# A change to a kernel

A Trainium2 kernel in raw Bass. Each change is traced through the code before it is run; then its result is given, and at the end why.

## The inputs

From the reference program:

~~~python
kernel_name = 'mk_conv_attn_hybrid_d2_conv_nhwc128_r4_65f8a1'
~~~

The reference program's inputs, by name, type and shape:

~~~text
x: float32 [8, 16, 16, 32]
L0_conv_w_in: float32 [32, 32]
L0_conv_b_in: float32 [32]
L0_conv_dw_w: float32 [3, 3, 1, 32]
L0_conv_dw_b: float32 [32]
L0_conv_ln_g: float32 [32]
L0_conv_ln_b: float32 [32]
L0_conv_w_off: float32 [32, 144]
L0_conv_b_off: float32 [144]
L0_conv_w_msk: float32 [32, 72]
L0_conv_b_msk: float32 [72]
L0_conv_w_out: float32 [32, 32]
L0_conv_b_out: float32 [32]
L1_ffn_router_w: float32 [32, 8]
L1_ffn_router_b: float32 [8]
L1_ffn_expert_w: float32 [8, 32, 32]
L1_ffn_expert_b: float32 [8, 32]
~~~

## The kernel

This version passes the check below. Parts that the changes do not touch are left out, as marked.

~~~python
from contextlib import ExitStack
import concourse.bass as bass
from concourse import mybir
F32 = mybir.dt.float32
I32 = mybir.dt.int32
ALU = mybir.AluOpType
ACT = mybir.ActivationFunctionType
AX = mybir.AxisListType.X
NI, H, W, C = 8, 16, 16, 32
P = NI * H
G, GC = 8, 4
K = 3
NP = K * K
NOFF, NMSK = 2 * NP * G, NP * G
NPROJ = NOFF + NMSK
PAD = 2 * NI
D = K
TW = 2 * K - 1
NX = 4
CHUNKS = tuple((x0, NX) for x0 in range(0, W, NX))
NCH = len(CHUNKS)
NJ = W * G
SLOTS = 3
PADY = K - 1
HP = H + 2 * PADY
VECTOR_PAIRS = ((0, 0), (0, 1), (1, 0), (0, 2), (1, 1), (1, 2))
POOL_PAIRS = ((2, 0), (2, 1), (2, 2))
PAIRS_OF_ROW = (((0, 0),), ((0, 1), (1, 0)), ((0, 2), (2, 0), (1, 1)), ((2, 1), (1, 2)), ((2, 2),))
PIECES = (((0, 2), (2, 5)), ((0, 5),), ((0, 5),), ((0, 5),), ((0, 2), (2, 4), (4, 5)))
HALVES = 2
GA = 2
GI = NI // GA
GT = GI * HALVES
NT = NI * HALVES
NE = 8
GN_EPS, CONV_EPS, LN_EPS = 1e-5, 1e-6, 1e-5
SCORE_BOUND = float(C)
LOG_EXP = "natural_log_exp_and_others"
OUT_OF_RACE = -1e30
WARM = {"start": 5, "group sums": 5, "squares": 4, "normalised": 1, "hats": 26, "layer norm": 0,
        "projection weights": 1, "token norm": 12, "lnT": 2, "second norm": 3,
        "second norm, last group": 6, "ln2T": 2}
def bcast(ap, dim, n):
    shape = list(ap.shape)
    return ap.unsqueeze(dim).to_broadcast(shape[:dim] + [n] + shape[dim:])
def hybrid_block(nc, a, out):
    with ExitStack() as ctx:
        def sb(name, shape, dt=F32):
            return ctx.enter_context(nc.sbuf_tensor(name, shape, dt))
        def sem(name):
            return ctx.enter_context(nc.semaphore(name))
# ... lines 52 to 65 left out
        ident = wide_ident[:, PAD:PAD + P]
# ... lines 67 to 100 left out
        images = sb("images", [P, TW, GC, HP, NI])
        image = images[:, K - 1, :, PADY:PADY + H, :].rearrange("p c y n -> p c (y n)")
        x_proj = sb("x_proj", [P, W * C])
# ... lines 104 to 110 left out
        den = sb("den", [P, W * G])
        rden = sb("rden", [P, W * G])
        prob = sb("prob", [P, NP, NJ])
        absoff = sb("absoff", [P, 2 * NP, NJ])
        over_all = sb("over_all", [P, 1])
        flag = sb("flag", [1, 1], I32)
        hat = sb("hat", [P, 2 * NP, D, NJ])
# ... lines 118 to 134 left out
        taps = image_flat[:, 0:SLOTS * TW * GC * P].rearrange("p (k t c j) -> p k t c j", k=SLOTS, t=TW, c=GC)
# ... lines 136 to 149 left out
        def late_part(i):
            return late[:, i * NT * C:(i + 1) * NT * C]
# ... lines 152 to 164 left out
            "p (a n h e c) -> p a n h e c", a=GA, n=GI, h=HALVES, e=NE)
        moe = late_part(3).rearrange("p (a n h c) -> p a n h c", a=GA, n=GI, h=HALVES)
        result = late_part(4).rearrange("p (a n h c) -> p a n h c", a=GA, n=GI, h=HALVES)
        ps = ctx.enter_context(nc.psum_tensor("ps", [P, 8, 512], F32))
        image_dram = nc.dram_tensor("image_dram", [P, W * C], F32).ap()
        x_in, vec_in, ln_in, w_in_in, b_in_in, proj_in, tok_in, late_in, img_stored, img_spread, img_in, stored = (
            sem(n) for n in ("x_in", "vec_in", "ln_in", "w_in_in", "b_in_in", "proj_in", "tok_in", "late_in",
                             "img_stored", "img_spread", "img_in", "stored"))
        pool_step, step, act_step = sem("pool_step"), sem("step"), sem("act_step")
        ones_ready, consts, conv_w_ready, w_in_ready, proj_w_ready, x_tok_ready, late_ready, my_made, den_ready, pool_weighted, middle_ready, edges_ready, tok2_ready, pair_summed = (
            sem(n) for n in ("ones_ready", "consts", "conv_w_ready", "w_in_ready", "proj_w_ready", "x_tok_ready", "late_ready",
                             "my_made", "den_ready", "pool_weighted", "middle_ready", "edges_ready", "tok2_ready", "pair_summed"))
        (xT_done, vec_T, ln_T, x_mean, x_var, conv_done, x_proj_done, conv_T, proj_done, coef_done, image_T, flag_sum,
         taps_used, samp_T, conv_out, lnT_done, scores_done, pv_done, att_done, ln2T_done, logits_done,
         gateT_done, experts_done, residual_done) = (
            sem(n) for n in ("xT_done", "vec_T", "ln_T", "x_mean", "x_var", "conv_done", "x_proj_done", "conv_T",
                             "proj_done", "coef_done", "image_T", "flag_sum", "taps_used", "samp_T", "conv_out",
                             "lnT_done", "scores_done", "pv_done", "att_done", "ln2T_done", "logits_done", "gateT_done",
                             "experts_done", "residual_done"))
        (tap_cols_ready, vec_cols_ready, ln_cols_ready, gn_rstd_ready, conv_squared, conv_rstd_ready, x_proj_ready, lower_ready, gT_ready, probs_ready, abs_ready,
         my_ready, over_ready, sampT_ready, tok_squared, tok_rstd_ready, exp_done, attT_ready, ln2T_ready,
         tok2_squared, tok2_rstd_ready, gap_exp, gateT_ready) = (
            sem(n) for n in ("tap_cols_ready", "vec_cols_ready", "ln_cols_ready", "gn_rstd_ready", "conv_squared", "conv_rstd_ready", "x_proj_ready", "lower_ready",
                             "gT_ready", "probs_ready", "abs_ready", "my_ready", "over_ready", "sampT_ready",
                             "tok_squared", "tok_rstd_ready", "exp_done", "attT_ready", "ln2T_ready",
                             "tok2_squared", "tok2_rstd_ready", "gap_exp", "gateT_ready"))
        (centring_ready, chan_mean_ready, x_summed, x_segments, x_normed, conv_summed, conv_normed,
         logits_read, upper_ready, last_hats, first_my, rden_ready, vector_weighted, image_ready, flag_ready, taps_ready, far_done, samp_ready, sampT_copied, tok_centred, tok_summed, tok_normed, lnT_ready, att_ready,
         tok2_centred, tok2_summed, tok2_normed, gap_ready, gate_ready, gated_ready, result_ready) = (
            sem(n) for n in ("centring_ready", "chan_mean_ready", "x_summed", "x_segments", "x_normed",
                             "conv_summed", "conv_normed", "logits_read", "upper_ready", "last_hats", "first_my", "rden_ready", "vector_weighted", "image_ready",
                             "flag_ready", "taps_ready", "far_done", "samp_ready", "sampT_copied", "tok_centred", "tok_summed",
                             "tok_normed", "lnT_ready", "att_ready", "tok2_centred", "tok2_summed", "tok2_normed", "gap_ready",
                             "gate_ready", "gated_ready", "result_ready"))
        block = ctx.enter_context(nc.Block())
        def pbank(b, n=512, at=0):
            return ps[:, b, at:at + n]
        proj_ps = ps[:, :, :].rearrange("p b (t j) -> p (b t) j", t=2)
        CHUNK_SLOT = (12, 8, 4, 0)
        COEF = (0, 2)
        MY = (4, 5)
        SAMPLED, SPARE = 6, 7
        CONV_OUT = PV = 3
        SCORE = (3, 4, 5, 6, 7, 0, 2, 1)
        EXPERT = (7, 0, 5, 6)
        def columns_of(ch):
            x0, nx = CHUNKS[ch]
            return slice(x0 * G, (x0 + nx) * G)
        def offsets_of(ch):
            slot = CHUNK_SLOT[ch]
            return proj_ps[:, slot:slot + NX, 0:NOFF].rearrange("p x (s g) -> p x s g", g=G)
        def hats_of(ch, d):
            return hat[:, :, d, columns_of(ch)].rearrange("p s (x g) -> p x s g", g=G)
        def my_bank(i):
            return pbank(MY[i % 2], K * NJ).rearrange("p (k j) -> p k j", k=K)
        def y_weights(engine, ky, dy, dst):
            return engine.tensor_tensor(dst, prob[:, ky:NP:K, :], hat[:, NP + ky:2 * NP:K, dy, :], ALU.mult)
        def x_weights(engine, ky, dy, rows):
            return engine.tensor_tensor(prod[:, ky, dy].rearrange("p (k d) j -> p k d j", d=D), bcast(rows, 2, D),
                                        hat[:, ky:NP:K, :, :], ALU.mult)
        def coef_rows(ty, t0, t1):
            b = COEF[ty % len(COEF)]
            return ps[:, b:b + 2, :].rearrange("p b j -> p (b j)")[:, t0 * P:t1 * P]
        def pieces_ready(ty, piece):
            return sum(len(p) for p in PIECES[:ty]) + piece + 1
        sampled = pbank(SAMPLED, GC * NJ).rearrange("p (c j) -> p j c", c=GC)
        def tokens_of(t, ga, side):
            return t.rearrange("n y (b s h) c -> s (y b) n (h c)", s=2, h=HALVES)[side, :, ga * GI:(ga + 1) * GI, :]
        def on_chip(buf, ga, side):
            return buf[64 * side:64 * side + 64, ga, :, :, :].rearrange("p n h c -> p n (h c)")
        @block.sync
        def _(sp):
# ... lines 237 to 256 left out
            sp.dma_start(router_b_row[:, :], a["router_b"].unsqueeze(0)).then_inc(late_in, 16)
            sp.wait_ge(image_ready, 1)
            for tx in (0, 1, 3, 4):
                lo, hi = max(0, G * (K - 1 - tx)), min(P, P + G * (K - 1 - tx))
                shift = G * (tx - (K - 1))
                sp.dma_start(images[lo:hi, tx, :, :, :], images[lo + shift:hi + shift, K - 1, :, :, :]).then_inc(img_in, 16)
            sp.wait_ge(flag_ready, 1)
            far = sp.value_load(flag[0:1, 0:1], min_val=0, max_val=1)
            with sp.If(far > 0):
# ... lines 266 to 280 left out
        def _(g):
            count = [0]
            def then(ins):
                count[0] += 1
                ins.then_inc(pool_step, 1)
                g.wait_ge(pool_step, count[0])
            def where(view, pattern, base, mult, op, fill):
                return g.affine_select(out=view, in_=view, compare_op=op, fill=fill, base=base,
                                       pattern=pattern, channel_multiplier=mult)
            g.memset(ones[:, :], 1.0).then_inc(ones_ready, 1)
            then(g.memset(wide_ident[:, :], 0.0))
            where(wide_ident[:, :], [[-1, P + 2 * PAD]], PAD, 1, ALU.not_equal, 1.0).then_inc(consts, 1)
            g.memset(eps[:, 0:1], GN_EPS)
            g.memset(eps[:, 1:2], CONV_EPS)
            g.memset(neg_bound[:, :], -SCORE_BOUND)
            g.memset(minus_one[:, :], -1.0)
            g.memset(tap_cols[:, :, :], 0.0).then_inc(consts, 1)
            g.memset(xnT[:, :, 0, :], 0.0)
            g.memset(xnT[:, :, H + 1, :], 0.0).then_inc(consts, 1)
            then(g.memset(quad_mask[:, :], 1.0))
            then(where(quad_mask[:, :], [[-32, 4]], 0, 1, ALU.is_ge, 0.0))
# ... lines 302 to 304 left out
            g.tensor_tensor(conv_w[:, :, :, :].rearrange("p d o c -> p (d o) c"),
                            bcast(tap_cols[:, :, :].rearrange("p d o -> p (d o)"), 2, C),
                            bcast(centring[:, :], 1, 6 * K), ALU.mult).then_inc(conv_w_ready, 1)
            g.wait_ge(w_in_in, 16)
            g.tensor_tensor(w_in_bd[:, :, :, :], bcast(w_in4[:, :].rearrange("p (g c) -> p c g", c=GC), 2, 4),
                            quad_mask[:, :].unsqueeze(1).unsqueeze(3).to_broadcast([P, GC, 4, G]),
                            ALU.mult).then_inc(w_in_ready, 1)
            then(g.memset(gT[:, 5, :], 0.0))
            g.memset(gT[96:97, :, :], 1.0).then_inc(consts, 1)
            g.wait_ge(consts, 4)
            then(g.tensor_tensor(proj_mask[:, :], quad_mask[0:97, 0:3],
                                 quad_mask[0:97, 3:4].to_broadcast([97, 3]), ALU.add))
            g.wait_ge(proj_in, 4 * 16)
            for q in range(3):
                g.tensor_scalar(proj_w[:, q, 0:NOFF].rearrange("p (t s g) -> p t s g", t=2, g=G),
                                proj_raw[:, 0:NOFF].rearrange("p (g s t) -> p t s g", g=G, t=2),
                                proj_mask[:, q:q + 1], None, ALU.mult)
                ins = g.tensor_scalar(proj_w[:, q, NOFF:NPROJ].rearrange("p (s g) -> p s g", g=G),
                                      proj_raw[:, NOFF:NPROJ].rearrange("p (g s) -> p s g", g=G),
                                      proj_mask[:, q:q + 1], None, ALU.mult)
            ins.then_inc(proj_w_ready, 1)
            g.memset(images[:, K - 1, :, 0:PADY, :], 0.0)
            then(g.memset(images[:, K - 1, :, PADY + H:HP, :], 0.0))
            then(g.memset(images[0:32, 0:2, :, :, :], 0.0))
            g.memset(images[96:128, 3:5, :, :, :], 0.0).then_inc(edges_ready, 1)
            g.wait_ge(edges_ready, 1)
            g.wait_ge(tok_in, 5 * 16)
            xt = x_tok[:, :, :, :, :].rearrange("p a n h c -> p (a n h) c")
            g.tensor_tensor(xt, xt, bcast(b_out_all[:, :], 1, NT), ALU.add).then_inc(x_tok_ready, 1)
            g.wait_ge(late_in, 8 * 16)
            g.tensor_tensor(w_out_bd[:, :, :], bcast(w_out4[:, :], 1, 4), bcast(quad_mask[:, :], 2, C),
                            ALU.mult).then_inc(late_ready, 1)
            g.tensor_tensor(router_bd[:, :, :], bcast(router4[:, :], 1, 4), bcast(quad_mask[:, :], 2, NE),
                            ALU.mult).then_inc(late_ready, 1)
            then(g.memset(tile_mask[:, :], 1.0))
            then(where(tile_mask[:, :], [[-NE, GT]], 0, 1, ALU.is_ge, 0.0))
            then(where(tile_mask[:, :], [[NE, GT]], NE - 1, -1, ALU.is_ge, 0.0))
            g.tensor_tensor(expert_b_bd[:, :, :], bcast(expert_b8[:, :], 1, GT),
                            bcast(tile_mask[:, :], 2, C), ALU.mult).then_inc(late_ready, 1)
            g.iota(priority[:, :], [[-1, NE]], base=NE, channel_multiplier=0,
                   allow_small_or_imprecise_dtypes=True)
# ... lines 346 to 348 left out
            g.iota(coord_ky[:, :], [[0, K], [1, K]], base=-1, channel_multiplier=0,
                   allow_small_or_imprecise_dtypes=True)
            g.iota(part_no[:, :], [[0, 1]], base=0, channel_multiplier=1)
            g.iota(pixel_no[:, :], [[1, W]], base=0, channel_multiplier=0,
                   allow_small_or_imprecise_dtypes=True).then_inc(late_ready, 1)
            for ch in range(NCH - 1):
                j = columns_of(ch)
                g.wait_ge(abs_ready, ch + 1)
                g.tensor_scalar(hat[:, :, 1, j], absoff[:, :, j], -1.0, 1.0, ALU.mult, ALU.add).then_inc(middle_ready, 1)
            g.wait_ge(probs_ready, NCH)
            g.wait_ge(lower_ready, NCH)
            g.wait_ge(upper_ready, NCH)
            g.wait_ge(last_hats, 1)
            g.wait_ge(middle_ready, NCH - 1)
            def rows_for_vector(*numbers):
                for i in numbers:
                    y_weights(g, *VECTOR_PAIRS[i], my[:, VECTOR_PAIRS[i][0], VECTOR_PAIRS[i][1]]).then_inc(my_made, 1)
            def own_pair(i):
                ky, dy = POOL_PAIRS[i]
                then(y_weights(g, ky, dy, my[:, ky, dy]))
                x_weights(g, ky, dy, my[:, ky, dy]).then_inc(pool_weighted, 1)
            g.wait_ge(first_my, 1)
            rows_for_vector(1, 2, 3, 4)
            own_pair(0)
# ... lines 373 to 377 left out
            then(g.tensor_tensor(gen_x[:, 0, :], gen_x[:, 0, :], gen_x[:, 1, :], ALU.add))
            g.tensor_tensor(den[:, :], gen_x[:, 0, :], prob[:, 8, :], ALU.add).then_inc(den_ready, 1)
            for ga in range(GA):
                g.wait_ge(att_ready, ga + 1)
                t = slice(ga * GT, (ga + 1) * GT)
                g.tensor_tensor(tok2[:, t, :], att[:, t, :], tok[:, t, :], ALU.add).then_inc(tok2_ready, 1)
            for pair in range(GA * GI // 2 - 1):
                ga, q = pair // 2, pair % 2 * 2
# ... lines 386 to 389 left out
                g.tensor_tensor(moe[:, ga, q:q + 2, :, :].rearrange("p q h c -> p (q h) c"), x[:, :, 0:C], x[:, :, C:2 * C],
                                ALU.add).then_inc(pair_summed, 1)
        @block.tensor
        def _(pe):
            def keep_warm(bank, n):
                for _ in range(n):
                    pe.matmul(pbank(bank, P), ident, ident, start=True, stop=True)
            pe.wait_ge(consts, 1)
            keep_warm(7, WARM["start"])
            pe.wait_ge(x_in, 2 * 16)
# ... lines 400 to 403 left out
            pe.transpose(pbank(1, NP + 1), vec_rows[:, :, :].rearrange("r q c -> r (q c)"),
                         ident[0:NP + 1, 0:NP + 1]).then_inc(vec_T, 1)
            keep_warm(7, WARM["group sums"])
            def over_segments(at, even, odd):
                mean = chan_mean[:, :, :].rearrange("p q c -> p (q c)")
                pe.matmul(pbank(0, NI, at), mean, even, start=True, stop=False)
                return pe.matmul(pbank(0, NI, at), mean, odd, start=False, stop=True)
# ... lines 411 to 432 left out
            pe.wait_ge(ln_in, 2 * 16)
            pe.transpose(pbank(5, 2), ln_rows[:, :, :].rearrange("r q c -> r (q c)"), ident[0:2, 0:2]).then_inc(ln_T, 1)
            pe.wait_ge(ones_ready, 1)
            pe.wait_ge(w_in_ready, 1)
            for c in range(GC):
                for b in range(4):
# ... lines 439 to 441 left out
            keep_warm(7, WARM["layer norm"])
            pe.wait_ge(conv_normed, 1)
            for t in range(6):
                n = min(3, W - 3 * t) * C
# ... lines 446 to 449 left out
            keep_warm(7, WARM["projection weights"])
            pe.wait_ge(proj_w_ready, 1)
            for ch, (x0, nx) in enumerate(CHUNKS):
                pe.wait_ge(gT_ready, (1, 2, 2, 3)[ch])
                if ch == 2:
                    pe.wait_ge(image_ready, 1)
                for i in range(nx):
                    x = x0 + i
                    ins = pe.matmul(proj_ps[:, CHUNK_SLOT[ch] + i, 0:NPROJ], gT[:, x // 3, :],
                                    proj_w[:, x % 3, :], start=True, stop=True)
                ins.then_inc(proj_done, 1)
            def add_weights(ty):
                if ty >= len(COEF):
                    pe.wait_ge(taps_ready, pieces_ready(ty - len(COEF), len(PIECES[ty - len(COEF)]) - 1))
                first = [True, True]
                for ky, dy in PAIRS_OF_ROW[ty]:
                    if (ky, dy) in VECTOR_PAIRS:
                        pe.wait_ge(vector_weighted, VECTOR_PAIRS.index((ky, dy)) + 1)
                    else:
                        pe.wait_ge(pool_weighted, POOL_PAIRS.index((ky, dy)) + 1)
                    for kx in range(K):
                        for dx in range(D):
                            tx = kx + dx
                            ins = pe.matmul(coef_rows(ty, tx, tx + 1), prod[:, ky, dy, kx * D + dx, :], ident,
                                            start=first[tx // 4], stop=((ky, dy) == PAIRS_OF_ROW[ty][-1] and kx == min(K - 1, tx)),
                                            is_transpose=True, skip_group_check=True)
                            first[tx // 4] = False
                ins.then_inc(coef_done, 1)
            def add_taps(ty):
                for piece, (t0, t1) in enumerate(PIECES[ty]):
                    pe.wait_ge(taps_ready, pieces_ready(ty, piece))
                    for tx in range(t0, t1):
                        for c in range(GC):
                            ins = pe.matmul(pbank(SAMPLED, NJ, c * NJ), taps[:, ty % SLOTS, tx, c, :], ident,
                                            start=(ty == 0 and tx == 0 and c == 0),
                                            stop=(ty == TW - 1 and tx == TW - 1), is_transpose=True,
                                            skip_group_check=True)
                ins.then_inc(taps_used, 1)
            pe.wait_ge(upper_ready, 1)
            pe.wait_ge(lower_ready, 1)
            keep_warm(SPARE, WARM["hats"])
            add_weights(0)
            add_weights(1)
            add_taps(0)
            add_weights(2)
            pe.wait_ge(over_ready, 1)
            pe.matmul(ps[0:1, SPARE, 0:1], over_all[:, :], ones[:, 0:1], start=True, stop=True).then_inc(flag_sum, 1)
            add_taps(1)
            add_weights(3)
            add_weights(4)
            add_taps(2)
            pe.wait_ge(flag_ready, 1)
            for c in range(GC):
                ins = pe.transpose(pbank(SPARE, P, c * P), image[:, c, :], ident)
            ins.then_inc(image_T, 1)
            add_taps(3)
            add_taps(4)
            pe.wait_ge(x_proj_ready, 1)
            for half, bank in enumerate((SPARE, 0)):
                pe.wait_ge(samp_ready, half + 1)
                for b in range(2):
                    ins = pe.transpose(pbank(bank, P, b * P),
                                       samp[:, (2 * half + b) * 4 * G:(2 * half + b + 1) * 4 * G, :].rearrange("p j c -> p (j c)"), ident)
                ins.then_inc(samp_T, 1)
            pe.wait_ge(late_ready, 1)
            pe.wait_ge(sampT_ready, 1)
            pe.wait_ge(sampT_copied, 1)
            for ga in range(GA):
                for side in range(2):
# ... lines 519 to 524 left out
            def channels_first(bank, src, ga):
                for h in range(HALVES):
                    i = ga * GT + h * GI
                    t = pe.transpose(pbank(bank, P, h * P), src[:, i:i + GI, :], ident)
                return t
            def scores(ga):
                for h in range(HALVES):
                    for q in range(GI):
                        ins = pe.matmul(pbank(SCORE[ga * GI + q], 2 * P, h * 2 * P), lnT[q * C:(q + 1) * C, ga, h, :],
                                        lnT[q * C:(q + 1) * C, ga, :, :], start=True, stop=True)
                        if h == HALVES - 1:
                            ins.then_inc(scores_done, 1)
            def weighted(ga):
                pe.wait_ge(exp_done, (ga + 1) * GI)
                for h in range(HALVES):
                    for q in range(GI):
                        ins = pe.matmul(ps[q * C:(q + 1) * C, PV + ga, 0:HALVES * P], tok_ln[:, ga * GT + h * GI + q, :],
                                        probs[:, ga * GI + q, h, :], start=(h == 0), stop=(h == HALVES - 1))
                ins.then_inc(pv_done, 1)
            def att_to_tokens(ga):
                pe.wait_ge(attT_ready, ga + 1)
                for h in range(HALVES):
                    ins = pe.transpose(pbank(PV + ga, P, (HALVES + h) * P), attT[:, ga, h * P:(h + 1) * P], ident)
                ins.then_inc(att_done, 1)
            def router_bias():
                pe.matmul(pbank(1, GT * NE), ones[0:1, :], bcast(router_b_row[:, :], 1, GT), start=True,
                          stop=False, skip_group_check=True)
            def router(ga):
                pe.wait_ge(ln2T_ready, ga + 1)
                for h in range(HALVES):
                    ins = pe.matmul(pbank(1, GI * NE, h * GI * NE), ln2T[:, ga, h, :], router_bd[:, :, :],
                                    start=False, stop=True, skip_group_check=True)
                ins.then_inc(logits_done, 1)
            def residual(ga):
                g = slice(ga * GT, (ga + 1) * GT)
                total = pbank(PV + ga, GT * C)
                pe.wait_ge(tok2_ready, ga + 1)
                pe.wait_ge(gate_ready, ga + 1)
                pe.transpose(ps[0:GT * NE, PV + ga, 2 * P:3 * P], gate[:, g, :], ident).then_inc(gateT_done, 1)
                pe.wait_ge(gateT_ready, ga + 1)
                pe.matmul(total, gateT[:, ga, :], expert_b_bd[:, :, :], start=True, stop=False)
                pe.matmul(total, ident, tok2[:, g, :], start=False, stop=True).then_inc(residual_done, 1)
            def experts(ga):
                for q in range(GI):
                    if ga > 0:
                        pe.wait_ge(gated_ready, (ga - 1) * GI + q + 1)
                    for h in range(HALVES):
                        ins = pe.matmul(pbank(EXPERT[q], NE * C, h * NE * C), ln2T[q * C:(q + 1) * C, ga, h, :],
                                        expert4[q * C:(q + 1) * C, :, :], start=True, stop=True)
                    ins.then_inc(experts_done, 1)
# ... lines 575 to 601 left out
        def _(act):
            count = [0]
            def then(ins):
                count[0] += 1
                ins.then_inc(act_step, 1)
                act.wait_ge(act_step, count[0])
            def inv_sqrt(dst, log, src, epsilon, scale):
                then(act.activation(log, src, ACT.Ln, bias=epsilon, scale=scale))
                return act.activation(dst, log, ACT.Exp, scale=-0.5)
# ... lines 611 to 614 left out
            act.preload_act_table_set(LOG_EXP)
            act.wait_ge(consts, 2)
            act.wait_ge(vec_T, 1)
            for xi in range(4):
                q = slice(32 * xi, 32 * xi + 32)
                act.activation(tap_cols[q, :, xi:xi + K], ps[q, 1, 0:NP].rearrange("p (d s) -> p d s", s=K)[:, :, ::-1],
                               ACT.Copy).then_inc(tap_cols_ready, 1)
            act.activation(vec_cols[:, :], pbank(1, 1, NP), ACT.Copy).then_inc(vec_cols_ready, 1)
            act.wait_ge(vec_cols_ready, 1)
            act.wait_ge(ones_ready, 1)
            act.activation(conv_bias[:, :], ones[0:C, :], ACT.Copy, scale=vec_cols[0:C, 0:1]).then_inc(vec_cols_ready, 1)
            act.wait_ge(x_var, 1)
            inv_sqrt(gn_rstd[:, :], gn_ln[:, :], pbank(0, NI, 64), eps[:, 0:1], 1.0).then_inc(gn_rstd_ready, 1)
            act.wait_ge(conv_done, 1)
            act.activation(c_sq[:, :], pbank(2), ACT.Square).then_inc(conv_squared, 1)
            act.wait_ge(ln_T, 1)
            act.activation(ln_cols[:, :], pbank(5, 2), ACT.Copy).then_inc(ln_cols_ready, 1)
            act.wait_ge(conv_summed, 1)
            inv_sqrt(c_rstd[:, :], c_ln[:, :], c_sum[:, :], eps[:, 1:2], 1.0 / C).then_inc(conv_rstd_ready, 1)
            act.preload_act_table(ACT.Gelu)
            act.wait_ge(consts, 4)
            act.wait_ge(ln_cols_ready, 1)
            for lo, hi, n in ((0, 2, 96), (2, 5, 96), (5, 6, 32)):
                act.wait_ge(conv_T, 1 if lo == 0 else 2)
                at = (lo if lo == 0 else lo - 2) * P
                act.activation(gT[0:n, lo:hi, :].rearrange("p t j -> p (t j)"),
                               ps[0:n, 0 if lo == 0 else 1, at:at + (hi - lo) * P], ACT.Gelu,
                               bias=ln_cols[0:n, 1:2], scale=ln_cols[0:n, 0:1]
                               ).then_inc(gT_ready, 1)
            act.preload_act_table_set(LOG_EXP)
            def exponentials(ch):
                act.wait_ge(logits_read, ch + 1)
                act.activation(prob[:, :, columns_of(ch)], prob[:, :, columns_of(ch)], ACT.Exp).then_inc(probs_ready, 1)
            def magnitudes(ch):
                act.activation(absoff[:, :, columns_of(ch)].rearrange("p s (x g) -> p x s g", g=G), offsets_of(ch),
                               ACT.Abs).then_inc(abs_ready, 1)
            def lower_hats(ch):
                act.activation(hats_of(ch, 0), offsets_of(ch), ACT.Relu, scale=-1.0).then_inc(lower_ready, 1)
            exponentials(0)
            act.wait_ge(upper_ready, 1)
            for ch in range(NCH):
                magnitudes(ch)
                lower_hats(ch)
                if ch + 1 < NCH:
                    exponentials(ch + 1)
                    act.wait_ge(upper_ready, ch + 2)
            def keep_rows(i):
                ky, dy = VECTOR_PAIRS[i]
                act.wait_ge(my_made, i)
                if i >= 2:
                    act.wait_ge(vector_weighted, i - 1)
                act.activation(my_bank(i), my[:, ky, dy], ACT.Copy).then_inc(my_ready, 1)
            for i in range(1, 5):
                keep_rows(i)
            act.wait_ge(middle_ready, NCH - 1)
            act.wait_ge(last_hats, 1)
            act.activation(absoff[:, :, :], absoff[:, :, :], ACT.Relu,
                           bias=minus_one[:, :], accum_out=over_all[:, :]).then_inc(over_ready, 1)
            keep_rows(5)
            act.wait_ge(image_T, 1)
            act.activation(x_proj[:, :].rearrange("p (j c) -> p c j", c=GC), pbank(SPARE).rearrange("p (c j) -> p c j", c=GC),
                           ACT.Copy).then_inc(x_proj_ready, 1)
            act.wait_ge(samp_T, 1)
            act.activation(sampT[:, :, :, 0:2].rearrange("p n y b -> p b y n"),
                           pbank(SPARE, 2 * P).rearrange("p (b y n) -> p b y n", b=2, n=NI),
                           ACT.Copy).then_inc(sampT_ready, 1)
            def squares(ga, centred, squared):
                g = slice(ga * GT, (ga + 1) * GT)
                act.wait_ge(centred, ga + 1)
                act.activation(tok_q[:, g, :], tok_c[:, g, :], ACT.Square).then_inc(squared, 1)
            def deviation(ga, summed, times, ready):
                g = slice(ga * GT, (ga + 1) * GT)
                act.wait_ge(summed, times)
                inv_sqrt(tok_r[:, g], tok_d[:, g], tok_v[:, g], eps[:, 0:1], 1.0 / C).then_inc(ready, 1)
            def exp_scores(n):
                act.wait_ge(scores_done, n + 1)
                act.activation(probs[:, n, :, :].rearrange("p h s -> p (h s)"), pbank(SCORE[n]), ACT.Exp,
                               bias=neg_bound[:, :]).then_inc(exp_done, 1)
            def keep_attT():
                act.wait_ge(pv_done, GA)
                act.activation(attT[:, 1, :], pbank(PV + 1, HALVES * P), ACT.Copy).then_inc(attT_ready, 1)
            def keep_ln2T(ga):
                act.wait_ge(ln2T_done, ga + 1)
                act.activation(ln2T[:, ga, :, :].rearrange("p h t -> p (h t)"), pbank(2, 2 * P), ACT.Copy
                               ).then_inc(ln2T_ready, 1)
            def gap_exponential(ga):
                g = slice(ga * GT, (ga + 1) * GT)
                act.wait_ge(gap_ready, ga + 1)
                act.activation(top[:, 2, g], top[:, 1, g], ACT.Exp).then_inc(gap_exp, 1)
            def keep_gateT(ga):
                act.wait_ge(gateT_done, ga + 1)
                act.activation(gateT[:, ga, :], ps[0:GT * NE, PV + ga, 2 * P:3 * P], ACT.Copy).then_inc(gateT_ready, 1)
            squares(0, tok_centred, tok_squared)
            squares(1, tok_centred, tok_squared)
# ... lines 709 to 726 left out
        def _(v):
            count = [0]
            def then(ins):
                count[0] += 1
                ins.then_inc(step, 1)
                v.wait_ge(step, count[0])
            v.wait_ge(consts, 1)
            then(v.tensor_reduce(same_channel[:, :], ident.rearrange("p (q c) -> p c q", c=C), AX, ALU.add))
            v.tensor_scalar(chan_mean[:, :, :], bcast(same_channel[:, :], 1, 4), 1.0 / 8, None, ALU.mult).then_inc(chan_mean_ready, 1)
# ... lines 736 to 755 left out
            v.wait_ge(conv_squared, 1)
            v.tensor_reduce(c_sum[:, :], c_sq[:, :].rearrange("p (x c) -> p x c", c=C), AX, ALU.add).then_inc(conv_summed, 1)
            v.wait_ge(conv_rstd_ready, 1)
            v.tensor_tensor(c_norm[:, :].rearrange("p (x c) -> p x c", c=C),
                            pbank(2).rearrange("p (x c) -> p x c", c=C), bcast(c_rstd[:, :], 2, C),
                            ALU.mult).then_inc(conv_normed, 1)
            v.wait_ge(x_proj_done, 1)
            v.wait_ge(b_in_in, 16)
            v.wait_ge(edges_ready, 1)
            v.tensor_tensor(image, pbank(3).rearrange("p (c j) -> p c j", c=GC), bcast(b_in_cols[:, :], 2, P),
                            ALU.add).then_inc(image_ready, 1)
            def mask_logits(ch):
                slot = CHUNK_SLOT[ch]
                v.wait_ge(proj_done, ch + 1)
                logits = proj_ps[:, slot:slot + NX, NOFF:NPROJ]
                lm = l_max[:, columns_of(ch)].rearrange("p (x g) -> p x g", g=G)
                then(v.tensor_reduce(lm, logits.rearrange("p x (s g) -> p x g s", g=G), AX, ALU.max))
                v.tensor_tensor(prob[:, :, columns_of(ch)].rearrange("p s (x g) -> p x s g", g=G),
                                logits.rearrange("p x (s g) -> p x s g", g=G), bcast(lm, 2, NP),
                                ALU.subtract).then_inc(logits_read, 1)
            def upper_hats(ch):
                v.tensor_scalar(hats_of(ch, 2), offsets_of(ch), 0.0, None, ALU.max).then_inc(upper_ready, 1)
            def products(ty):
                v.wait_ge(coef_done, ty + 1)
                if ty >= SLOTS:
                    v.wait_ge(taps_used, ty - SLOTS + 1)
                for t0, t1 in PIECES[ty]:
                    v.tensor_tensor(taps[:, ty % SLOTS, t0:t1, :, :],
                                    bcast(coef_rows(ty, t0, t1).rearrange("p (t j) -> p t j", j=P), 2, GC),
                                    images[:, t0:t1, :, ty:ty + H, :].rearrange("p t c y n -> p t c (y n)"),
                                    ALU.mult).then_inc(taps_ready, 1)
            def weights(i):
                if i > 0:
                    v.wait_ge(my_ready, i)
                x_weights(v, *VECTOR_PAIRS[i], my_bank(i)).then_inc(vector_weighted, 1)
            for ch in range(NCH):
                mask_logits(ch)
                upper_hats(ch)
            j = columns_of(NCH - 1)
            v.wait_ge(abs_ready, NCH)
            v.tensor_scalar(hat[:, :, 1, j], absoff[:, :, j], -1.0, 1.0, ALU.mult, ALU.add).then_inc(last_hats, 1)
            v.wait_ge(last_hats, 1)
            v.wait_ge(upper_ready, NCH)
            v.wait_ge(probs_ready, NCH)
            v.wait_ge(lower_ready, NCH)
            v.wait_ge(middle_ready, NCH - 1)
            y_weights(v, *VECTOR_PAIRS[0], my_bank(0)).then_inc(first_my, 1)
            v.wait_ge(first_my, 1)
            weights(0)
            weights(1)
            weights(2)
            v.wait_ge(img_in, 4 * 16)
            products(0)
            weights(3)
            weights(4)
            products(1)
            weights(5)
            products(2)
            v.wait_ge(flag_sum, 1)
            v.tensor_scalar(flag[:, :], ps[0:1, SPARE, 0:1], 0.0, None, ALU.is_gt).then_inc(flag_ready, 1)
            products(3)
            v.wait_ge(den_ready, 1)
            v.reciprocal(rden[:, :], den[:, :]).then_inc(rden_ready, 1)
            products(4)
            v.wait_ge(flag_ready, 1)
            far = v.value_load(flag[0:1, 0:1], min_val=0, max_val=1)
            with v.If(far > 0):
                v.wait_ge(img_spread, NI * 16)
                v.wait_ge(late_ready, 4)
                v.wait_ge(taps_used, TW)
                v.tensor_scalar(row_no[:, :], part_no[:, :], NI.bit_length() - 1, None, ALU.logical_shift_right)
                v.drain()
# ... lines 828 to 838 left out
                def nearness(coords, number):
                    v.tensor_scalar(gen_d, coords[:, :, :], number, 1.0, ALU.subtract, ALU.add)
                    v.drain()
                    v.tensor_scalar(gen_q, gen_d, -1.0, 2.0, ALU.mult, ALU.add)
                    v.drain()
                    v.tensor_tensor(gen_d, gen_d, gen_q, ALU.min)
                    v.drain()
# ... lines 846 to 865 left out
                v.drain()
            v.drain().then_inc(far_done, 1)
            v.wait_ge(taps_used, TW)
            v.wait_ge(far_done, 1)
            v.wait_ge(rden_ready, 1)
            for half in range(2):
                j = slice(half * NJ // 2, (half + 1) * NJ // 2)
                v.tensor_tensor(samp[:, j, :], sampled[:, j, :], bcast(rden[:, j], 2, GC), ALU.mult).then_inc(samp_ready, 1)
            v.wait_ge(samp_T, 2)
            v.tensor_copy(sampT[:, :, :, 2:4].rearrange("p n y b -> p b y n"),
                          pbank(0, 2 * P).rearrange("p (b y n) -> p b y n", b=2, n=NI)).then_inc(sampT_copied, 1)
            def group(ga):
                return slice(ga * GT, (ga + 1) * GT)
            def centre(ga, src, centred):
                g = group(ga)
                then(v.tensor_reduce(tok_s[:, g], src[:, g, :], AX, ALU.add))
                v.scalar_tensor_tensor(out=tok_c[:, g, :], in0=bcast(tok_s[:, g], 2, C), scalar=-1.0 / C,
                                       in1=src[:, g, :], op0=ALU.mult, op1=ALU.add).then_inc(centred, 1)
            def sum_squares(ga, squared):
                v.wait_ge(squared, ga + 1)
                return v.tensor_reduce(tok_v[:, group(ga)], tok_q[:, group(ga), :], AX, ALU.add)
            def scale(ga, dst, normed):
                g = group(ga)
                v.tensor_tensor(dst[:, g, :], tok_c[:, g, :], bcast(tok_r[:, g], 2, C), ALU.mult).then_inc(normed, 1)
            def by_deviation(ga, dst, ready, times, normed):
                v.wait_ge(ready, times)
                scale(ga, dst, normed)
# ... lines 893 to 906 left out
            def row_sums(n):
                ga, q = n // GI, n % GI
                v.wait_ge(exp_done, n + 1)
                return v.tensor_reduce(att_d[:, ga * GT + q:(ga + 1) * GT:GI], probs[:, n, :, :], AX, ALU.add)
            def attended(ga):
                g = group(ga)
                v.wait_ge(att_done, ga + 1)
                o = pbank(PV + ga, GT * C, HALVES * P).rearrange("p (t c) -> p t c", c=C)
                v.tensor_tensor(att[:, g, :], o, bcast(att_r[:, g], 2, C), ALU.mult).then_inc(att_ready, 1)
                v.wait_ge(att_ready, ga + 1)
                v.tensor_tensor(tok_c[:, g, :], tok_c[:, g, :], att[:, g, :], ALU.add).then_inc(tok2_centred, 1)
# ... lines 918 to 945 left out
            def gated_experts(ga):
                by_image = gate[:, group(ga), :].rearrange("p (h q) e -> p q h e", h=HALVES)
                for q in range(GI):
                    v.wait_ge(experts_done, ga * GI + q + 1)
                    v.tensor_tensor(gated[:, ga, q, :, :, :], pbank(EXPERT[q]).rearrange("p (h e c) -> p h e c", h=HALVES, e=NE),
                                    bcast(by_image[:, q, :, :], 3, C), ALU.mult).then_inc(gated_ready, 1)
# ... lines 952 to 972 left out
            def finish(ga):
                v.wait_ge(residual_done, ga + 1)
                v.tensor_tensor(result[:, ga].rearrange("p q h c -> p h q c"),
                                pbank(PV + ga, GT * C).rearrange("p (h q c) -> p h q c", h=HALVES, q=GI),
                                moe[:, ga].rearrange("p q h c -> p h q c"), ALU.add).then_inc(result_ready, 1)
# ... lines 978 to 984 left out
_ARGS = {"x": "x", "L0_conv_w_in": "w_in", "L0_conv_b_in": "b_in", "L0_conv_dw_w": "dw_w",
# ... lines 986 to 989 left out
def kernel(**inputs):
# ... lines 991 to 995 left out
    for name, short in _ARGS.items():
        arr = np.ascontiguousarray(inputs[name])
        arrays[f"in_{short}"] = arr
        aps[short] = nc.dram_tensor(f"in_{short}", arr.shape, F32, kind="ExternalInput").ap()
    out = nc.dram_tensor("out_dram", (NI, H, W, C), F32, kind="ExternalOutput").ap()
# ... lines 1001 to 1003 left out
~~~

## The check

Each version is built for the chip and then run in the instruction-level simulator with its race detector on. The run must end, and the outputs must be finite and agree with the reference within bounds. A version can fail by a data race, a semaphore race, a deadlock, NaN or inf, wrong values, a read of memory that it has not written, or a refusal by the build. The simulator fills memory that was never written with NaN and refuses most reads of bytes that still belong to an earlier tile. The race detector takes semaphore waits and drains, with what follows from them, as order. Queue order serves between TensorE's matmuls and transposes, except in the row-tile case below; on another engine it does not order a compute instruction's write after an earlier compute instruction's read, whatever the distance. It also counts as data races, when nothing orders them, two engines on one PSUM bank and 32-partition quadrant, reads included; two matmuls from different row tiles of one tiling mode into one bank and quadrant; and two Pool instructions in which different Q7 cores both read or both write the same 16 partitions, the cores being counted from each operand's start partition. A wait on an engine's compute instruction covers its earlier compute instructions. Most reads of SBUF or PSUM bytes last written under another tensor's name are refused, padding included.

## Change 1, to the kernel above

~~~diff
--- before.py
+++ after.py
@@ -37,7 +37,7 @@
 SCORE_BOUND = float(C)
 LOG_EXP = "natural_log_exp_and_others"
 OUT_OF_RACE = -1e30
-WARM = {"start": 5, "group sums": 5, "squares": 4, "normalised": 1, "hats": 26, "layer norm": 0,
+WARM = {"start": 5, "group sums": 5, "squares": 4, "normalised": 1, "hats": 22, "layer norm": 10,
         "projection weights": 1, "token norm": 12, "lnT": 2, "second norm": 3,
         "second norm, last group": 6, "ln2T": 2}
 def bcast(ap, dim, n):
@@ -171,9 +171,9 @@
             sem(n) for n in ("x_in", "vec_in", "ln_in", "w_in_in", "b_in_in", "proj_in", "tok_in", "late_in",
                              "img_stored", "img_spread", "img_in", "stored"))
         pool_step, step, act_step = sem("pool_step"), sem("step"), sem("act_step")
-        ones_ready, consts, conv_w_ready, w_in_ready, proj_w_ready, x_tok_ready, late_ready, my_made, den_ready, pool_weighted, middle_ready, edges_ready, tok2_ready, pair_summed = (
+        ones_ready, consts, conv_w_ready, w_in_ready, proj_w_ready, x_tok_ready, late_ready, my_made, den_ready, pool_lower_ready, pool_weighted, middle_ready, edges_ready, tok2_ready, pair_summed = (
             sem(n) for n in ("ones_ready", "consts", "conv_w_ready", "w_in_ready", "proj_w_ready", "x_tok_ready", "late_ready",
-                             "my_made", "den_ready", "pool_weighted", "middle_ready", "edges_ready", "tok2_ready", "pair_summed"))
+                             "my_made", "den_ready", "pool_lower_ready", "pool_weighted", "middle_ready", "edges_ready", "tok2_ready", "pair_summed"))
         (xT_done, vec_T, ln_T, x_mean, x_var, conv_done, x_proj_done, conv_T, proj_done, coef_done, image_T, flag_sum,
          taps_used, samp_T, conv_out, lnT_done, scores_done, pv_done, att_done, ln2T_done, logits_done,
          gateT_done, experts_done, residual_done) = (
@@ -182,17 +182,17 @@
                              "lnT_done", "scores_done", "pv_done", "att_done", "ln2T_done", "logits_done", "gateT_done",
                              "experts_done", "residual_done"))
         (tap_cols_ready, vec_cols_ready, ln_cols_ready, gn_rstd_ready, conv_squared, conv_rstd_ready, x_proj_ready, lower_ready, gT_ready, probs_ready, abs_ready,
-         my_ready, over_ready, sampT_ready, tok_squared, tok_rstd_ready, exp_done, attT_ready, ln2T_ready,
+         my_ready, over_ready, rden_ready, sampT_ready, tok_squared, tok_rstd_ready, exp_done, attT_ready, ln2T_ready,
          tok2_squared, tok2_rstd_ready, gap_exp, gateT_ready) = (
             sem(n) for n in ("tap_cols_ready", "vec_cols_ready", "ln_cols_ready", "gn_rstd_ready", "conv_squared", "conv_rstd_ready", "x_proj_ready", "lower_ready",
-                             "gT_ready", "probs_ready", "abs_ready", "my_ready", "over_ready", "sampT_ready",
+                             "gT_ready", "probs_ready", "abs_ready", "my_ready", "over_ready", "rden_ready", "sampT_ready",
                              "tok_squared", "tok_rstd_ready", "exp_done", "attT_ready", "ln2T_ready",
                              "tok2_squared", "tok2_rstd_ready", "gap_exp", "gateT_ready"))
         (centring_ready, chan_mean_ready, x_summed, x_segments, x_normed, conv_summed, conv_normed,
-         logits_read, upper_ready, last_hats, first_my, rden_ready, vector_weighted, image_ready, flag_ready, taps_ready, far_done, samp_ready, sampT_copied, tok_centred, tok_summed, tok_normed, lnT_ready, att_ready,
+         logits_read, upper_ready, last_hats, first_my, vector_weighted, image_ready, flag_ready, taps_ready, far_done, samp_ready, sampT_copied, tok_centred, tok_summed, tok_normed, lnT_ready, att_ready,
          tok2_centred, tok2_summed, tok2_normed, gap_ready, gate_ready, gated_ready, result_ready) = (
             sem(n) for n in ("centring_ready", "chan_mean_ready", "x_summed", "x_segments", "x_normed",
-                             "conv_summed", "conv_normed", "logits_read", "upper_ready", "last_hats", "first_my", "rden_ready", "vector_weighted", "image_ready",
+                             "conv_summed", "conv_normed", "logits_read", "upper_ready", "last_hats", "first_my", "vector_weighted", "image_ready",
                              "flag_ready", "taps_ready", "far_done", "samp_ready", "sampT_copied", "tok_centred", "tok_summed",
                              "tok_normed", "lnT_ready", "att_ready", "tok2_centred", "tok2_summed", "tok2_normed", "gap_ready",
                              "gate_ready", "gated_ready", "result_ready"))
@@ -201,12 +201,16 @@
             return ps[:, b, at:at + n]
         proj_ps = ps[:, :, :].rearrange("p b (t j) -> p (b t) j", t=2)
         CHUNK_SLOT = (12, 8, 4, 0)
+        ACT_LOWER = (0, 3)
         COEF = (0, 2)
         MY = (4, 5)
         SAMPLED, SPARE = 6, 7
         CONV_OUT = PV = 3
         SCORE = (3, 4, 5, 6, 7, 0, 2, 1)
         EXPERT = (7, 0, 5, 6)
+        def pixels_of(ty):
+            lo, hi = max(0, K - 1 - ty), min(H, H + K - 1 - ty)
+            return lo, hi
         def columns_of(ch):
             x0, nx = CHUNKS[ch]
             return slice(x0 * G, (x0 + nx) * G)
@@ -326,7 +330,10 @@
             g.memset(images[:, K - 1, :, 0:PADY, :], 0.0)
             then(g.memset(images[:, K - 1, :, PADY + H:HP, :], 0.0))
             then(g.memset(images[0:32, 0:2, :, :, :], 0.0))
-            g.memset(images[96:128, 3:5, :, :, :], 0.0).then_inc(edges_ready, 1)
+            then(g.memset(images[96:128, 3:5, :, :, :], 0.0))
+            for ty in range(K - 1):
+                ins = g.memset(taps[:, ty, :, :, 0:NI * pixels_of(ty)[0]], 0.0)
+            ins.then_inc(edges_ready, 1)
             g.wait_ge(edges_ready, 1)
             g.wait_ge(tok_in, 5 * 16)
             xt = x_tok[:, :, :, :, :].rearrange("p a n h c -> p (a n h) c")
@@ -355,8 +362,12 @@
                 j = columns_of(ch)
                 g.wait_ge(abs_ready, ch + 1)
                 g.tensor_scalar(hat[:, :, 1, j], absoff[:, :, j], -1.0, 1.0, ALU.mult, ALU.add).then_inc(middle_ready, 1)
+                if ch not in ACT_LOWER:
+                    g.wait_ge(upper_ready, ch + 1)
+                    g.tensor_tensor(hat[:, :, 0, j], absoff[:, :, j], hat[:, :, 2, j], ALU.subtract).then_inc(pool_lower_ready, 1)
             g.wait_ge(probs_ready, NCH)
-            g.wait_ge(lower_ready, NCH)
+            g.wait_ge(lower_ready, len(ACT_LOWER))
+            g.wait_ge(pool_lower_ready, NCH - len(ACT_LOWER))
             g.wait_ge(upper_ready, NCH)
             g.wait_ge(last_hats, 1)
             g.wait_ge(middle_ready, NCH - 1)
@@ -480,28 +491,29 @@
                     pe.wait_ge(taps_ready, pieces_ready(ty, piece))
                     for tx in range(t0, t1):
                         for c in range(GC):
-                            ins = pe.matmul(pbank(SAMPLED, NJ, c * NJ), taps[:, ty % SLOTS, tx, c, :], ident,
+                            last = NI * pixels_of(ty)[1]
+                            ins = pe.matmul(ps[0:last, SAMPLED, c * NJ:(c + 1) * NJ], taps[:, ty % SLOTS, tx, c, 0:last], ident,
                                             start=(ty == 0 and tx == 0 and c == 0),
                                             stop=(ty == TW - 1 and tx == TW - 1), is_transpose=True,
                                             skip_group_check=True)
                 ins.then_inc(taps_used, 1)
             pe.wait_ge(upper_ready, 1)
-            pe.wait_ge(lower_ready, 1)
-            keep_warm(SPARE, WARM["hats"])
+            pe.wait_ge(abs_ready, 1)
+            for c in range(GC):
+                ins = pe.transpose(pbank(SPARE, P, c * P), image[:, c, :], ident)
+            ins.then_inc(image_T, 1)
+            keep_warm(SAMPLED, WARM["hats"])
             add_weights(0)
             add_weights(1)
             add_taps(0)
             add_weights(2)
             pe.wait_ge(over_ready, 1)
+            pe.wait_ge(x_proj_ready, 1)
             pe.matmul(ps[0:1, SPARE, 0:1], over_all[:, :], ones[:, 0:1], start=True, stop=True).then_inc(flag_sum, 1)
             add_taps(1)
             add_weights(3)
             add_weights(4)
             add_taps(2)
-            pe.wait_ge(flag_ready, 1)
-            for c in range(GC):
-                ins = pe.transpose(pbank(SPARE, P, c * P), image[:, c, :], ident)
-            ins.then_inc(image_T, 1)
             add_taps(3)
             add_taps(4)
             pe.wait_ge(x_proj_ready, 1)
@@ -653,8 +665,9 @@
             exponentials(0)
             act.wait_ge(upper_ready, 1)
             for ch in range(NCH):
+                if ch in ACT_LOWER:
+                    lower_hats(ch)
                 magnitudes(ch)
-                lower_hats(ch)
                 if ch + 1 < NCH:
                     exponentials(ch + 1)
                     act.wait_ge(upper_ready, ch + 2)
@@ -666,14 +679,17 @@
                 act.activation(my_bank(i), my[:, ky, dy], ACT.Copy).then_inc(my_ready, 1)
             for i in range(1, 5):
                 keep_rows(i)
+            act.wait_ge(image_T, 1)
+            act.activation(x_proj[:, :].rearrange("p (j c) -> p c j", c=GC), pbank(SPARE).rearrange("p (c j) -> p c j", c=GC),
+                           ACT.Copy).then_inc(x_proj_ready, 1)
             act.wait_ge(middle_ready, NCH - 1)
             act.wait_ge(last_hats, 1)
             act.activation(absoff[:, :, :], absoff[:, :, :], ACT.Relu,
                            bias=minus_one[:, :], accum_out=over_all[:, :]).then_inc(over_ready, 1)
             keep_rows(5)
-            act.wait_ge(image_T, 1)
-            act.activation(x_proj[:, :].rearrange("p (j c) -> p c j", c=GC), pbank(SPARE).rearrange("p (c j) -> p c j", c=GC),
-                           ACT.Copy).then_inc(x_proj_ready, 1)
+            act.wait_ge(den_ready, 1)
+            then(act.activation(rden[:, :], den[:, :], ACT.Ln))
+            act.activation(rden[:, :], rden[:, :], ACT.Exp, scale=-1.0).then_inc(rden_ready, 1)
             act.wait_ge(samp_T, 1)
             act.activation(sampT[:, :, :, 0:2].rearrange("p n y b -> p b y n"),
                            pbank(SPARE, 2 * P).rearrange("p (b y n) -> p b y n", b=2, n=NI),
@@ -779,10 +795,11 @@
                 v.wait_ge(coef_done, ty + 1)
                 if ty >= SLOTS:
                     v.wait_ge(taps_used, ty - SLOTS + 1)
+                y0, y1 = pixels_of(ty)
                 for t0, t1 in PIECES[ty]:
-                    v.tensor_tensor(taps[:, ty % SLOTS, t0:t1, :, :],
-                                    bcast(coef_rows(ty, t0, t1).rearrange("p (t j) -> p t j", j=P), 2, GC),
-                                    images[:, t0:t1, :, ty:ty + H, :].rearrange("p t c y n -> p t c (y n)"),
+                    v.tensor_tensor(taps[:, ty % SLOTS, t0:t1, :, y0 * NI:y1 * NI],
+                                    bcast(coef_rows(ty, t0, t1).rearrange("p (t j) -> p t j", j=P)[:, :, y0 * NI:y1 * NI], 2, GC),
+                                    images[:, t0:t1, :, ty + y0:ty + y1, :].rearrange("p t c y n -> p t c (y n)"),
                                     ALU.mult).then_inc(taps_ready, 1)
             def weights(i):
                 if i > 0:
@@ -791,16 +808,17 @@
             for ch in range(NCH):
                 mask_logits(ch)
                 upper_hats(ch)
+            v.wait_ge(upper_ready, NCH)
+            v.wait_ge(probs_ready, NCH)
+            v.wait_ge(lower_ready, len(ACT_LOWER))
+            v.wait_ge(pool_lower_ready, NCH - len(ACT_LOWER))
+            y_weights(v, *VECTOR_PAIRS[0], my_bank(0)).then_inc(first_my, 1)
             j = columns_of(NCH - 1)
             v.wait_ge(abs_ready, NCH)
             v.tensor_scalar(hat[:, :, 1, j], absoff[:, :, j], -1.0, 1.0, ALU.mult, ALU.add).then_inc(last_hats, 1)
+            v.wait_ge(first_my, 1)
             v.wait_ge(last_hats, 1)
-            v.wait_ge(upper_ready, NCH)
-            v.wait_ge(probs_ready, NCH)
-            v.wait_ge(lower_ready, NCH)
             v.wait_ge(middle_ready, NCH - 1)
-            y_weights(v, *VECTOR_PAIRS[0], my_bank(0)).then_inc(first_my, 1)
-            v.wait_ge(first_my, 1)
             weights(0)
             weights(1)
             weights(2)
@@ -814,8 +832,6 @@
             v.wait_ge(flag_sum, 1)
             v.tensor_scalar(flag[:, :], ps[0:1, SPARE, 0:1], 0.0, None, ALU.is_gt).then_inc(flag_ready, 1)
             products(3)
-            v.wait_ge(den_ready, 1)
-            v.reciprocal(rden[:, :], den[:, :]).then_inc(rden_ready, 1)
             products(4)
             v.wait_ge(flag_ready, 1)
             far = v.value_load(flag[0:1, 0:1], min_val=0, max_val=1)
~~~

### Trace

1. Hunks in order.
   - WARM: hats 26→22, layer norm 0→10.
   - Semaphores: `pool_lower_ready` added; `rden_ready` moved within the lists.
   - Helpers: `ACT_LOWER`, `pixels_of`.
   - Pool: two memsets into `taps`, and lower hats for chunks 1 and 2.
   - PE: `add_taps` output cut to `0:last`; image transposes moved ahead of the weights; warm bank 7→6; `x_proj_ready` waited before the flag matmul.
   - ACT: lower hats before magnitudes, on chunks 0 and 3 only; `x_proj` copy earlier; Ln/Exp for `rden`.
   - Vector: `products` cut to y0:y1; first `y_weights` before `last_hats`; reciprocal and `den_ready` wait removed.

2. Layer-norm warmup: ten matmuls into bank 7. The neighbouring printed call `keep_warm(7, WARM["projection weights"])` already writes that bank, and chunk 0 (slots 12–15, banks 6 and 7) comes later on the same PE queue. Lines 411 to 449 are partly left out; no printed reader of bank 7 exists there.

3. `pixels_of` by hand (K-1=2, H=16): ty=0 gives (2,16), ty=1 (1,16), ty=2 (0,16), ty=3 (0,15), ty=4 (0,14). Image rows used are ty+y0 to ty+y1: 2:16, 2:17, 2:18, 3:18, 4:18. The real image occupies rows 2 to 17, so only zero padding is dropped. The sums are unchanged.

4. Are all bytes PE reads in `taps` written? Slot 0 at ty=0: memset 0:32, product 32:128. Slot 1 at ty=1: memset 0:16, product 16:128. Slot 2 is whole. Slot 0 at ty=3: product 0:120, read 0:120. Slot 1 at ty=4: product 0:112, read 0:112. Every read is covered. The memsets increment `edges_ready`, Vector waits `edges_ready` before writing `image`, and PE waits Vector's `taps_ready`. The later overwrite of slot 0 has the same order plus `taps_used`.

5. Pool cores: `images[96:128]` counts cores from partition 96, whereas the `taps` memset counts from 0. Could different cores clash on a partition group? `then(g.memset(images[96:128...` waits before the next one. The two `taps` memsets share one core mapping. Whether `image_flat` shares bytes with an early buffer is in omitted lines; no printed line says so.

6. Cut transposes: stationary `[128, 120]`, moving `ident [128,128]`, output `ps[0:120, 6, c*128:...]`. Shapes match, the start partition is 0, and the elements are fp32. The start at ty=0, c=0 has M=128, so it clears the bank's bits over all quadrants, warm leftovers included, and c=1..3 then overwrite. Trips ty=3 and 4 accumulate on partitions 0:120 and 0:112 and leave the rest, as the Trainium skill's PSUM page says of inactive partitions. Partitions 112:128 keep their sums.

7. Product operands: `taps` is (t, c, j) with 96 of 128 columns, coef is (t, broadcast c, j), and images is (t, c, y·n contiguous). Each has three free dims. Only coef is PSUM, so the one-PSUM-input rule holds.

8. PE image transposes into bank 7, warmup into bank 6. Chunk 0's readers are Vector `mask_logits(0)` and `upper_hats(0)`, covered by `upper_ready` 1. ACT now does `lower_hats(0)`, then `magnitudes(0)`; `abs_ready` 1 covers both, since a wait on an engine's compute instruction covers its earlier compute instructions. `image` was already waited for by PE at ch==2. Closed.

9. Lower hats on Pool: |o| − max(o,0) = max(−o,0), the same value. Inputs: `abs_ready` ch+1 and `upper_ready` ch+1 are waited. Increments come at ch=1 and 2, total 2 = NCH−2; ACT gives 2 at chunks 0 and 3. Consumers wait for both counts.

10. ACT overwrites `absoff` in place after `middle_ready` 3. Chunk 2's Pool subtraction, which reads `absoff`, follows that increment. Is it unordered? `middle_ready` alone would leave it so. But ACT has by then run `keep_rows(1)` to `keep_rows(4)`, each with `act.wait_ge(my_made, i)`, and Pool increments `my_made` only after `g.wait_ge(pool_lower_ready, ...)`. The order holds.

11. Vector's early `y_weights` writes bank 4, chunk 1's home. ACT `magnitudes(1)` is earlier than `lower_hats(3)`, which `lower_ready` 2 covers. It reads `hat` at dy=0 and `prob`, all waited. ACT may still be in `magnitudes(3)`, banks 0 and 1, which are different banks. PE's `add_weights(0)` into 0 and 1 waits `vector_weighted` 1, after Vector's `abs_ready` 4. Keep-row writes to bank 5 follow `my_made` 1, whose chain contains `lower_ready` 2 and `upper_ready` 4.

12. SPARE afterwards: ACT reads it for `x_proj`. PE waits `x_proj_ready` before the flag matmul. Vector reads the flag after `flag_sum`, and PE's next use waits `samp_ready` 1, later on Vector. Dropping PE's `flag_ready` wait leaves nothing open.

13. Cycle check: ACT's `image_T` needs only PE's transposes, which need `upper_ready` 1 and `abs_ready` 1. Up to `add_weights(2)` PE needs `vector_weighted` 5, hence `my_ready` 4, which precedes the `x_proj` copy. `keep_rows(5)` needs `vector_weighted` 4 and `my_made` 5. `den_ready` comes from Pool, whose printed waits need nothing later from ACT. Lines 373 to 377 are left out. No cycle appears.

14. `rden`: Ln, then Exp with scale −1 gives 1/den. `den` holds at least one exp(0)=1, so its log is finite and at most ln 9. Both functions are in the preloaded `LOG_EXP`. `then` orders the in-place pair, and Vector waits `rden_ready`. The exp error of some hundred ULP is about 1e-5 relative, smaller than a usual bound.

15. Removing Vector's `den_ready` wait also removed an order before the far branch. Pool uses `gen_x` as scratch, and the far branch uses `gen_d` and `gen_q`. Their storage and the branch's `gen_x` use are in omitted lines, and the branch runs only for offsets beyond 1. On the untaken path `rden_ready` restores the order. This is a residual risk, as is any hidden read of `rden` in that branch.

16. Weighing: no printed line gives a fault. The riskiest new access is the Pool read of `absoff` for chunk 2 against ACT's in-place Relu; `act.wait_ge(my_made, i)` behind Pool's `pool_lower_ready` wait closes it. What remains is hidden aliasing of `image_flat` and the far branch. The forecast is a pass.

Verdict before the run: it passes the check (chance of passing: 81 in 100).

### Result

The version passed the check.

## Why change 1 passed

A near version failed with a data race:

~~~text
RaceCondition: Serialization hazard (Pool instruction with Q7 core 0 writing SBUF partitions 96-111 then Pool instruction with Q7 core 6 writing SBUF partitions 96-111): the earlier instruction is Pool instruction #33 and engine Pool is only synchronized with Pool instructions through #32 when the current instruction issues; two Q7 cores both reading, or both writing, the same 16 SBUF partitions at the same time can corrupt data and hang the Pool engine (seen on trn2 hardware). Make the Pool engine wait for the earlier instruction's completion before it issues the current one.
Earlier instruction:
[cut]
~~~

From that version to this one:

~~~diff
--- before.py
+++ after.py
@@ -331,5 +331,5 @@
             then(g.memset(images[:, K - 1, :, PADY + H:HP, :], 0.0))
             then(g.memset(images[0:32, 0:2, :, :, :], 0.0))
-            g.memset(images[96:128, 3:5, :, :, :], 0.0)
+            then(g.memset(images[96:128, 3:5, :, :, :], 0.0))
             for ty in range(K - 1):
                 ins = g.memset(taps[:, ty, :, :, 0:NI * pixels_of(ty)[0]], 0.0)
@@ -499,5 +499,5 @@
                 ins.then_inc(taps_used, 1)
             pe.wait_ge(upper_ready, 1)
-            pe.wait_ge(lower_ready, 1)
+            pe.wait_ge(abs_ready, 1)
             for c in range(GC):
                 ins = pe.transpose(pbank(SPARE, P, c * P), image[:, c, :], ident)
~~~

The place most easily broken is the Pool run of clears. `images[96:128, 3:5, :, :, :]` starts at partition 96, so core 0 writes 96-111. The added memset of `taps[:, ty, :, :, 0:NI * pixels_of(ty)[0]]` starts at partition 0, so core 6 writes 96-111. Different cores write the same 16 partitions, and Pool issue order does not hold the second back.

The passing line `then(g.memset(images[96:128, 3:5, :, :, :], 0.0))` increments `pool_step` and makes Pool wait for it before the first `taps` memset. The near version had that memset bare. Its message names core 0, then core 6, both writing 96-111, with Pool synchronized only through #32 while #33 was outstanding. Instruction #33 is likely that bare memset, and the later one the first `taps` memset; the message prints no source line.

The rule on two cores writing the same 16 partitions comes from the message. The GPSIMD skill page supports it: consecutive Pool instructions are no barrier between the cores. The two `taps` memsets both start at partition 0, so each core keeps its own partitions. In the kernel before the change, the bare memset carried `edges_ready` and was followed by `g.wait_ge(edges_ready, 1)`, which protected it.

On a chip. No chip run of this version is shown, and a pass in the simulator leaves that open.

The trace in hindsight. The forecast was right. Step 5 decided it: it asked about cores counted from 96 against cores counted from 0 and closed that with the `then` line. Step 16 ranked the `absoff` read as riskier, whereas the shown near failure was the Pool memset pair.

Step 4 is false in "memset 0:32, product 32:128" and "memset 0:16, product 16:128": with `NI` 8 they are 0:16 and 16:128, then 0:8 and 8:128. Step 7 is false in "96 of 128 columns": at ty=0 it is 14 × 8 = 112. Coverage holds with the right numbers.

Steps 2, 5, 13 and 15 left doubts on left-out lines. The pass clears the tested run of them in the simulator; it does not show whether the far branch was taken. Step 14's bound was a guess that the pass bears out.

To carry over. When a Pool instruction is added next to one whose operand starts at another partition, map cores to partitions from each start and look for a completion wait between the two wherever different cores write the same 16 partitions.
